# A change to a kernel

A Trainium2 kernel in raw Bass. Each change is traced through the code before it is run; then its result is given, and at the end why.

## The inputs

From the reference program:

~~~python
kernel_name = 'mk_conv_seq_d2_conv_nhwc256_r4_bc0e19'
~~~

The reference program's inputs, by name, type and shape:

~~~text
x: float32 [16, 56, 56, 64]
L0_conv_gamma: float32 [64]
L0_conv_beta: float32 [64]
L1_conv_n1_g: float32 [64]
L1_conv_n1_b: float32 [64]
L1_conv_n2_g: float32 [64]
L1_conv_n2_b: float32 [64]
L1_conv_w1: float32 [2, 8, 8, 8]
L1_conv_b1: float32 [2, 8, 8]
L1_conv_w2: float32 [2, 8, 8, 8]
L1_conv_b2: float32 [2, 8, 8]
L1_conv_mw1: float32 [64, 256]
L1_conv_mb1: float32 [256]
L1_conv_mw2: float32 [256, 64]
L1_conv_mb2: float32 [64]
~~~

## The kernel

This version passes the check below. Parts that the changes do not touch are left out, as marked.

~~~python
from contextlib import ExitStack
import numpy as np
import concourse.bass as bass
from concourse import mybir
F32 = mybir.dt.float32
F32R = mybir.dt.float32r
I32 = mybir.dt.int32
ALU = mybir.AluOpType
ACT = mybir.ActivationFunctionType
AX_X = mybir.AxisListType.X
B, H, W, C = 16, 56, 56, 64
N_TOK = B * H * W
NB = 8
BS = C // NB
HID = 4 * C
KF = H // 2 + 1
PAIRS = B // 2
ROWS = 2 * H
RP = 128
FREE = W * C
WP = W // 2
CH = C // 2
KR = 2 * KF
KHP = (KF + 1) // 2
SPEC = KF * KF
EPS_COV, EPS_LN, LAM = 1e-3, 1e-5, 0.01
HH = HID // 2
RSQRT_GUESS = 1597463007.0
SLICES = 7
SW = W // SLICES
S1, S2, L1, L2, INVW, FIN, B_CHUNKS = 0, 8, 16, 24, 32, 40, 48
A_CHUNKS = 14
BANK_X, BANK_M, BANK_HID = 0, 3, 4
def first(i):
    return i == 0
def last_pair(i):
    return i == PAIRS - 1
L1_DVE = (1, 3, 5, 7)
B_READERS = [("act",)] * B_CHUNKS
# ... lines 40 to 44 left out
def b_done(who, k):
    return sum(who in readers for readers in B_READERS[:k + 1])
B_ACT, B_DVE = (b_done(who, B_CHUNKS - 1) for who in ("act", "dve"))
X_BESIDE = {1: [[0], [], [1], []], 2: [[2], [], [3], []], 3: [[4], [5], [6], []]}
def x_bank(i, k):
    if i == 0:
        return 5 + k % 2
    return BANK_M if i == 1 and k % 2 == 1 else BANK_X
def before_in_bank(banks):
    last = {b: k for k, b in enumerate(banks)}
    out = []
    for k, b in enumerate(banks):
        out.append((last[b], k <= last[b] and b not in banks[:k]))
        last[b] = k
    return out
B_BANK = [(1, 2, 4, 5, 6, 7)[k % 6] if k < L2 else 1 + k % 2 for k in range(B_CHUNKS)]
FIRST_WHITEN = (0, 1, 2, 3, 4, 5, 6)
Y0_DVE = 40
WIDE = 4
ORDER = (4, 0, 1, 2, 3, 5, 6, 7)
WHITEN = (BANK_X,) * 5 + (1, 2)
B_BEFORE = before_in_bank(B_BANK)
def mlp_order(i):
    order = [("n2", 0), ("n2", 1)] if last_pair(i) else [("n2", 0)]
    for s in range(SLICES):
        order += [("hid", s, m, v) for m in range(2) for v in range(2)]
        if last_pair(i):
            order += [("out", s - 2)] * (s > 1) + [("mlp", s - 1)] * (s > 0) + [("n2", s + 2)] * (s < SLICES - 2)
        else:
            order += [("mlp", s - 1)] * (s > 0) + [("n2", s + 1)] * (s < SLICES - 1) + [("out", s - 1)] * (s > 0)
    if last_pair(i):
        return order + [("mlp", SLICES - 1), ("out", SLICES - 2), ("out", SLICES - 1)]
    return order + [("mlp", SLICES - 1), ("out", SLICES - 1)]
def mlp_bank(i, what):
    if what[0] == "hid":
        return BANK_HID + 2 * what[2] + what[3]
    if last_pair(i):
        return {"n2": BANK_X, "mlp": (BANK_M, 2)[what[1] % 2], "out": 1}[what[0]]
    return BANK_X if i == PAIRS - 2 and what == ("out", SLICES - 2) else BANK_M
class MlpChunks:
    def __init__(self, i):
        self.order = mlp_order(i)
        self.at = {what: k for k, what in enumerate(self.order)}
        self.bank = [mlp_bank(i, what) for what in self.order]
        self.before = before_in_bank(self.bank)
        self.act_done = {what: n + 1 for n, what in enumerate(what for what in self.order if what[0] != "out")}
CH_MLP = [MlpChunks(i) for i in range(PAIRS)]
C_CHUNKS = len(CH_MLP[0].order)
C_ACT, C_DVE = len(CH_MLP[0].act_done), SLICES
def out_done(s):
    return s + 1
CONST_COLS = {"ident": 128, "below": C, "minus": C, "f1": KR, "f2": KR, "invw": 112, "invh": 2 * RP,
              "mask1": 256, "mask2": 128}
PARAM_COLS = {"w1": 512, "w2": 256, "mw1": HID, "mw2": 2 * C, "beta": C, "g1": C, "b1": C, "mb2": 1,
              "fb2": 128, "gamma": 1, "g2": 1, "b2": 1, "fb1": 2, "mb1": 2, "g1c": 2, "b1c": 2}
def offsets(cols):
    at, out = 0, {}
    for name, n in cols.items():
        out[name] = (at, at + n)
        at += n
    return out, at
def build(nc, x, consts, params, out):
# ... lines 107 to 110 left out
    with ExitStack() as ctx:
        def sb(name, shape, dtype=F32):
            return ctx.enter_context(nc.sbuf_tensor(name, shape, dtype))
        def sem(name):
            return ctx.enter_context(nc.semaphore(name))
        cst = sb("cst", [128, c_n])
        prm = sb("prm", [128, p_n])
        def cc(name, rows=128):
            return cst[0:rows, c_at[name][0]:c_at[name][1]]
        def pp(name, rows=128):
            return prm[0:rows, p_at[name][0]:p_at[name][1]]
# ... lines 122 to 129 left out
        CW = 130
# ... lines 131 to 148 left out
        psum = ctx.enter_context(nc.psum_tensor("psum", [128, 8, 512], F32))
# ... lines 150 to 179 left out
        DV_IDENT = 3
        DV_GRAM = DV_IDENT + 3
        DV_ROW = DV_GRAM + 1
        DV_NEG = DV_ROW + 2
        DV_COV = DV_NEG + 2
        DV_ELIM = DV_COV + 4 * (C - 1) - 1
        DV_DIAG = DV_ELIM + 3
        DV_W = DV_DIAG + 1 + 3 * 3 + 2
        DV_WY = DV_W + 2
# ... lines 189 to 214 left out
        def quarter(q, cols):
            return slice(q * WP // 4 * cols, (q + 1) * WP // 4 * cols)
        def bc(ap2, n):
            return ap2.unsqueeze(2).broadcast_to((RP, n, C))
        def row(name, n):
            return pp(name, RP).unsqueeze(1).broadcast_to((RP, n, C))
        def half_h(k):
            return h_w[:, :, :, k * WP:(k + 1) * WP]
        def row_h(name):
            return pp(name, RP).unsqueeze(2).broadcast_to((RP, C, W))
        def layer_1_parts(k):
            part, half, b = k // 4, k // 2 % 2, k % 2
            a, z = L1_PARTS[part]
            t = bank[B_BANK[L1 + k]][:, 0:(z - a) * KF]
            return [(o_v[C * b:C * b + C, half, s, a:z, :], t[C * s:C * s + C, :].rearrange("p (k w) -> p k w", w=KF),
                     pp("fb1")[C * s:C * s + C, half:half + 1]) for s in range(2)]
        with nc.Block() as block:
# ... lines 232 to 250 left out
                def load(p):
                    src = x_v[ORDER[p]]
                    sp.dma_start(xin[:], src).then_inc(x_in, 16)
                def store(p, s):
                    sp.wait_ge(c_dve, p * C_DVE + out_done(s))
                    o = out_v[ORDER[p]]
                    for b in range(2):
                        sp.dma_start(o[H * b:H * b + H, s * SW * C:(s + 1) * SW * C],
                                     oslice[C * b:C * b + H, s % 2, :]).then_inc(stored[s % 2], 16)
# ... lines 260 to 288 left out
                def scale_and_bias(i):
                    h3 = h_nat.rearrange("p (c w) -> p c w", w=W)
                    pool.wait_ge(norm1_step, 4 * i + 4)
                    nc.gpsimd.tensor_tensor(h3, h3, row_h("g1"), ALU.mult).then_inc(h_scaled, 1)
                    pool.wait_ge(h_scaled, i)
                    nc.gpsimd.tensor_tensor(h3, h3, row_h("b1"), ALU.add).then_inc(h_ready, 1)
                def first_residual():
                    h3 = h_nat.rearrange("p (c w) -> p c w", w=W)
                    y3, r3 = (t.rearrange("p (w c) -> p w c", c=C) for t in (ybuf[:], rf[0]))
                    pool.wait_ge(norm1_step, 4)
                    nc.gpsimd.tensor_tensor(r3, y3, row("b1", W), ALU.add).then_inc(r_begun, 1)
                    pool.wait_ge(pe_b, S2)
                    nc.gpsimd.tensor_tensor(h3, h3, row_h("g1"), ALU.mult).then_inc(h0_scaled, 1)
                    pool.wait_ge(r_begun, 1)
                    pool.wait_ge(h0_scaled, 1)
                    nc.gpsimd.tensor_tensor(r4[0], r4[0], h_tok, ALU.add).then_inc(r_ready, 1)
                def residual(i):
                    pool.wait_ge(h_ready, i)
                    for k in range(2):
                        ws = slice(k * WP, (k + 1) * WP)
                        if i > 1:
                            pool.wait_ge(c_dve, (i - 2) * C_DVE + out_done(3 + 3 * k))
                        nc.gpsimd.tensor_tensor(r4[i % 2][:, ws], h_tok[:, ws], y4[:, ws], ALU.add).then_inc(r_ready, 1)
                def shrunk_sum(i):
                    for c in range(8):
                        half, k = c // 4, c % 4
                        n = L2_KH[k] * C
                        pool.wait_ge(shrunk, i * 8 + c + 1)
                        yk = y_w[:, half, 8 * k:8 * k + L2_KH[k]]
                        a, b = (m[:, c % L2_BUFS, 0:n].rearrange("p (k b j) -> p k b j", b=2, j=CH) for m in (layer2, clamped))
                        nc.gpsimd.tensor_tensor(yk, a, b, ALU.subtract).then_inc(y_ready, 1)
# ... lines 320 to 330 left out
            def _(dve):
                def rsqrt_newton(r, v, t, link):
                    link(nc.vector.tensor_scalar(r.bitcast(I32), v.bitcast(I32), -0.5, RSQRT_GUESS, ALU.mult, ALU.add))
                    for _ in range(3):
                        link(nc.vector.tensor_tensor(t, r, r, ALU.mult))
                        link(nc.vector.scalar_tensor_tensor(t, v, -0.5, t, ALU.mult, ALU.mult))
                        link(nc.vector.scalar_tensor_tensor(r, t, 1.5, r, ALU.add, ALU.mult))
                def covariance_and_factor():
                    count = [0]
                    def link(ins, wait=True):
                        ins.then_inc(s_dve, 1)
                        count[0] += 1
                        if wait:
                            dve.wait_ge(s_dve, count[0])
# ... lines 345 to 349 left out
                    def centred(t, cols_out, cols_in):
                        n = (cols_in.stop - cols_in.start) // (2 * C)
                        return nc.vector.tensor_tensor(
                            cent[t % 2][0:ROWS, cols_out].rearrange("p (w k) -> p w k", k=CW)[:, :, 1:1 + 2 * C].rearrange("p w (t c) -> p w t c", t=2),
                            xbuf[t % 4][0:ROWS, cols_in].rearrange("p (w t c) -> p w t c", t=2, c=C),
                            pilot[0:ROWS, :].unsqueeze(1).unsqueeze(1).broadcast_to((ROWS, n, 2, C)),
                            ALU.subtract)
                    def centre(t):
                        dve.wait_ge(s_x[t % 4], 16 * (t // 4) + (0 if t % 4 == 0 else 16))
                        if t >= 2:
                            dve.wait_ge(s_gram, t - 1)
                        centred(t, slice(0, WP * CW), slice(0, FREE)).then_inc(s_cent, 1)
# ... lines 362 to 424 left out
                            wy[C * v:C * v + C, C * v:C * v + C].rearrange("p (j h) -> p h j", h=2),
                            wt_ps.rearrange("p (h j) -> p h j", h=2)))
                    assert count[0] == DV_WY
                def folded_weights():
                    dve.wait_ge(s_mlp_ps, 2)
                    nc.vector.tensor_tensor(hbias[:], hb_ps, pp("mb1"), ALU.add).then_inc(s_mlp, 1)
                    nc.vector.scalar_tensor_tensor(mw1s[:], mwm_ps, -float(ROWS) / C, mw1s[:], ALU.mult, ALU.add).then_inc(s_mlp, 1)
                def masked_weights():
                    dve.wait_ge(s_cst, 16)
                    for s in range(2):
                        for h in range(2):
                            cols = slice(256 * s + 128 * h, 256 * s + 128 * h + 128)
                            nc.vector.tensor_tensor(w1s[:, cols], pp("w1")[:, cols], cc("mask1")[:, 128 * s:128 * s + 128],
                                                    ALU.mult).then_inc(s_masked, 1)
                    for h in range(2):
                        nc.vector.tensor_tensor(w2s[:, 128 * h:128 * h + 128], pp("w2")[:, 128 * h:128 * h + 128], cc("mask2"),
                                                ALU.mult).then_inc(s_masked, 1)
                LN_LINKS = (17, 15)
                def stat_w(src, ws):
                    for w in ws:
                        last = nc.vector.bn_stats(stats[:, w, :], src[:, w * C:(w + 1) * C])
                    return last
                def mean_rstd(i, ln, half=None):
                    count = [1]
                    ws = slice(0, W) if half is None else slice(WP * half, WP * half + WP)
                    def link(ins):
                        ins.then_inc(ln_step[ln], 1)
                        count[0] += 1
                        return count[0]
                    def need(n):
                        dve.wait_ge(ln_step[ln], i * LN_LINKS[ln] + n + (LN_LINKS[ln] if half == 1 else 0))
                    need(1)
                    me, ve, mo, vo = (stats[:, ws, j] for j in (1, 2, 4, 5))
                    mean, dev, var, rstd, t = (small[:, 5 * ln + j, ws] for j in range(5))
                    a = link(nc.vector.tensor_tensor(dev, me, mo, ALU.subtract))
                    link(nc.vector.scalar_tensor_tensor(var, ve, C * EPS_LN, vo, ALU.add, ALU.add))
                    if ln == 0:
                        b = link(nc.vector.tensor_tensor(mean, me, mo, ALU.add))
                    need(a)
                    a = link(nc.vector.scalar_tensor_tensor(dev, dev, 0.25, dev, ALU.mult, ALU.mult))
                    if ln == 0:
                        need(b)
                        link(nc.vector.tensor_scalar(mean, mean, 0.5, None, ALU.mult))
                    need(a)
                    need(link(nc.vector.scalar_tensor_tensor(var, var, 1.0 / C, dev, ALU.mult, ALU.add)))
                    rsqrt_newton(rstd, var, t, lambda ins: need(link(ins)))
                    assert count[0] == LN_LINKS[ln]
                def norm_count(i, n):
                    return i * 4 + n
                def half_w(t, k):
                    return t[:, k * WP * C:(k + 1) * WP * C].rearrange("p (w c) -> p w c", c=C)
                def multiply_rstd(i, k):
                    nc.vector.tensor_tensor(half_w(n2, k), half_w(rf[i % 2], k), bc(small[:, 8, k * WP:(k + 1) * WP], WP),
                                            ALU.mult).then_inc(n2_ready, 1)
                def ln1_stats(i, parts):
                    dve.wait_ge(whitened, (i + 1) * 7)
                    for q in parts:
                        last = stat_w(ybuf, range(7 * q, 7 * q + 7))
                        if q == 7:
                            last.then_inc(ln_step[0], 1)
                def ln1_subtract(i, k):
                    ws = slice(k * WP, (k + 1) * WP)
                    if i == 1 and k == 0:
                        dve.wait_ge(r_ready, 1)
                    nc.vector.tensor_tensor(h_tok[:, ws], ybuf[:].rearrange("p (w j h) -> p w j h", j=CH, h=2)[:, ws],
                                            small[:, 0, ws].unsqueeze(2).unsqueeze(2).broadcast_to((RP, WP, CH, 2)),
                                            ALU.subtract).then_inc(norm1_step, 1)
                def ln1_rstd(i, k):
                    dve.wait_ge(norm1_step, norm_count(i, 2 * k + 1))
                    nc.vector.tensor_tensor(half_h(k), half_h(k),
                                            small[:, 3, k * WP:(k + 1) * WP].unsqueeze(1).unsqueeze(1).broadcast_to((RP, CH, 2, WP)),
                                            ALU.mult).then_inc(norm1_step, 1)
                def ln2(i):
                    mean_rstd(i, 1)
                    if i < PAIRS - 2:
                        ev_whiten(i + 2, [0])
                    for k in range(2):
                        multiply_rstd(i, k)
                def ev_whiten(i, ks):
                    if i == 1:
                        dve.wait_ge(r_begun, 1)
                    else:
                        dve.wait_ge(r_ready, 2 * i - 1)
                    for k in ks:
                        dve.wait_ge(pe_a, i * A_CHUNKS + 7 + k + 1)
                        nc.vector.tensor_tensor(
                            ybuf[:, k * 512:(k + 1) * 512].rearrange("p (w c) -> p w c", c=C),
                            bank[WHITEN[k]].rearrange("p (w c) -> p w c", c=C),
                            row("beta", 8), ALU.add).then_inc(whitened, 1)
                def ev_layer_1(i):
                    for k in L1_DVE:
                        dve.wait_ge(pe_b, i * B_CHUNKS + L1 + k + 1)
                        for dst, src, bias in layer_1_parts(k):
                            last = nc.vector.tensor_scalar(dst, src, bias, 0.0, ALU.add, ALU.max)
                        last.then_inc(b_dve, 1)
                def ev_layer_2(i, cs):
                    for c in cs:
                        half, k = c // 4, c % 4
                        dve.wait_ge(pe_b, i * B_CHUNKS + L2 + c + 1)
                        if c >= L2_BUFS or i > 0:
                            dve.wait_ge(y_ready, i * 8 + c - L2_BUFS + 1)
                        n = L2_KH[k] * C
                        nc.vector.tensor_tensor(
                            layer2[:, c % L2_BUFS, 0:n].rearrange("p (k m) -> p k m", m=C),
                            bank[B_BANK[L2 + c]][:, 0:n].rearrange("p (k m) -> p k m", m=C),
                            pp("fb2")[:, C * half:C * half + C].unsqueeze(1).broadcast_to((128, n // C, C)),
                            ALU.add).then_inc(b_dve, 1)
                        dve.wait_ge(b_dve, i * B_DVE + b_done("dve", L2 + c))
                        nc.vector.tensor_scalar(clamped[:, c % L2_BUFS, 0:n], layer2[:, c % L2_BUFS, 0:n], LAM, -LAM,
                                                ALU.min, ALU.max).then_inc(shrunk, 1)
                def ev_mlp(i, s):
                    k = CH_MLP[i].at["out", s]
                    dve.wait_ge(pe_c, i * C_CHUNKS + k + 1)
                    uses = 4 if s % 2 == 0 else 3
                    if s >= 2 or i > 0:
                        dve.wait_ge(stored[s % 2], 32 * (i * uses + s // 2))
                    nc.vector.tensor_tensor(
                        oslice[:, s % 2, :].rearrange("p (w h j) -> p w h j", h=2, j=CH),
                        bank[CH_MLP[i].bank[k]].rearrange("p (w h j) -> p w h j", h=2, j=CH),
                        rf[i % 2][:, s * SW * C:(s + 1) * SW * C].rearrange("p (w j h) -> p w h j", h=2, j=CH),
                        ALU.add).then_inc(c_dve, 1)
                def ev_inv_h(i, ks):
                    for k in ks:
                        if k == 0:
                            dve.wait_ge(r_ready, 2 * i + 1)
                        dve.wait_ge(pe_b, i * B_CHUNKS + FIN + k + 1)
                        q, h, c2 = k // 4, k // 2 % 2, k % 2
                        r = rf[i % 2].rearrange("p (w d j h) -> p w d j h", j=CH // 2, d=2, h=2)[:, q * WP:(q + 1) * WP, c2, :, h]
                        nc.vector.tensor_tensor(r, bank[B_BANK[FIN + k]][:, 0:7 * C].rearrange("p (w j) -> p w j", w=WP),
                                                r, ALU.add).then_inc(b_dve, 1)
                def ln2_stats(i, k):
                    dve.wait_ge(b_dve, i * B_DVE + b_done("dve", FIN + 4 * (k // 4) + 3))
                    last = stat_w(rf[i % 2], range(7 * k, 7 * k + 7))
                    if k == 7 or k == 3 and last_pair(i):
                        last.then_inc(ln_step[1], 1)
                def step(i, ahead, behind):
                    def slice_(s, e0, e1, e2, e3):
                        e0()
                        e1()
                        e2()
                        if behind and s > 0:
                            ev_mlp(i - 1, s - 1)
                        e3()
                    def next_(what, *args):
                        if ahead:
                            what(i + 1, *args)
                    if behind:
                        ln2_stats(i - 1, 4)
                        if i > 1:
                            ev_mlp(i - 2, SLICES - 1)
                        for k in range(5, 8):
                            ln2_stats(i - 1, k)
                        ln2(i - 1)
                    next_(ev_whiten, [1] if behind else [0, 1])
                    ev_layer_1(i)
                    if i == 0:
                        folded_weights()
                    slice_(0, lambda: next_(ev_whiten, [2, 3, 4]), lambda: next_(ev_whiten, [5]),
                           lambda: next_(ev_whiten, [6]), lambda: next_(ln1_stats, [0]))
                    slice_(1, lambda: ev_layer_2(i, [0]), lambda: (ev_layer_2(i, [1]), next_(ln1_stats, [1])),
                           lambda: ev_layer_2(i, [2]), lambda: (ev_layer_2(i, [3]), next_(ln1_stats, [2])))
                    slice_(2, lambda: (ev_layer_2(i, [4]), next_(ln1_stats, [3])),
                           lambda: (ev_layer_2(i, [5]), next_(ln1_stats, [4])),
                           lambda: ev_layer_2(i, [6]), lambda: (ev_layer_2(i, [7]), next_(ln1_stats, [5])))
                    slice_(3, lambda: next_(ln1_stats, [6, 7]), lambda: next_(mean_rstd, 0),
                           lambda: next_(ln1_subtract, 0), lambda: None)
                    slice_(4, lambda: next_(ln1_rstd, 0), lambda: next_(ln1_subtract, 1), lambda: None,
                           lambda: next_(ln1_rstd, 1))
                    slice_(5, lambda: ev_inv_h(i, [0, 1]), lambda: None, lambda: ev_inv_h(i, [2, 3]), lambda: None)
                    if ahead:
                        slice_(6, lambda: ev_inv_h(i, [4, 5]), lambda: (ln2_stats(i, 0), ln2_stats(i, 1)),
                               lambda: ev_inv_h(i, [6, 7]), lambda: (ln2_stats(i, 2), ln2_stats(i, 3)))
                def last_mlp(i):
                    for k in range(4):
                        ln2_stats(i, k)
                    ev_inv_h(i, [4, 5])
                    mean_rstd(i, 1, 0)
                    multiply_rstd(i, 0)
                    ev_mlp(i - 1, SLICES - 2)
                    ev_inv_h(i, [6, 7])
                    ev_mlp(i - 1, SLICES - 1)
                    for k in range(4, 8):
                        ln2_stats(i, k)
                    mean_rstd(i, 1, 1)
                    multiply_rstd(i, 1)
                    for s in range(SLICES):
                        ev_mlp(i, s)
                def first_h():
                    for k in range(7):
                        dve.wait_ge(whitened, k + 1)
                        last = stat_w(ybuf, range(8 * k, 8 * k + 8))
                    last.then_inc(ln_step[0], 1)
                    mean_rstd(0, 0)
                    late, early = slice(Y0_DVE, W), slice(0, Y0_DVE)
                    nc.vector.scalar_tensor_tensor(small[:, 4, late], small[:, 0, late], -1.0, small[:, 3, late],
                                                   ALU.mult, ALU.mult).then_inc(h0_shift, 1)
                    y4 = ybuf[:].rearrange("p (w j h) -> p w j h", j=CH, h=2)
                    mean, rstd = (small[:, j, early].unsqueeze(2).unsqueeze(2).broadcast_to((RP, Y0_DVE, CH, 2)) for j in (0, 3))
                    nc.vector.tensor_tensor(h_tok[:, early], y4[:, early], mean, ALU.subtract).then_inc(h0_sub, 1)
                    dve.wait_ge(h0_sub, 1)
                    nc.vector.tensor_tensor(h_tok[:, early], h_tok[:, early], rstd, ALU.mult).then_inc(norm1_step, 2)
                    masked_weights()
                covariance_and_factor()
                first_h()
                step(0, True, False)
                for i in range(1, PAIRS - 1):
                    step(i, True, True)
                step(PAIRS - 1, False, True)
                last_mlp(PAIRS - 1)
            @block.tensor
            def _(pe):
                def covariance():
                    pe.wait_ge(s_ones, 1)
                    pe.wait_ge(s_first[0], 16)
                    nc.tensor.matmul(pil, pilot_w[:], xin[:, 0:C], start=True, stop=True).then_inc(s_pilot, 1)
                    def gram_tile(t):
                        for w in range(WP):
                            if t in (0, PAIRS - 1) and w % 7 == 0 and w < 21:
                                pe.wait_ge(s_cent_part, w // 7 + (1 if t == 0 else 4))
                            if w == (21 if t in (0, PAIRS - 1) else 0):
                                pe.wait_ge(s_cent, t + 1)
                            pair = cent[t % 2][0:ROWS, w * CW:w * CW + CW]
                            if t < WIDE:
                                last = nc.tensor.matmul(gram, pair[:, 1:1 + 2 * C], pair, start=(t == 0 and w == 0), stop=False,
                                                        skip_group_check=True)
                                continue
                            for v in range(2):
                                cols = slice(v * (C + 1), (v + 1) * (C + 1))
                                last = nc.tensor.matmul(gram[C * v:C * v + C, cols], pair[:, 1 + C * v:1 + C * v + C], pair[:, cols],
                                                        start=False, stop=False, skip_group_check=True)
                        last.then_inc(s_gram, 1)
                    for t in range(PAIRS):
                        gram_tile(t)
                        if t == 0:
                            pe.wait_ge(s_beta, 16)
# ... lines 660 to 670 left out
                def mean_column():
                    pe.wait_ge(s_dve, DV_COV)
                    nc.tensor.matmul(mcol_ps, rowd[:, 2 * C:4 * C], ident[0:1, 0:1], start=True, stop=True).then_inc(s_negm, 1)
                def beta_rows(k):
                    nc.tensor.matmul(bank[FIRST_WHITEN[k]], one_row[:],
                                     beta_row[:].unsqueeze(1).broadcast_to((1, 8, C)), start=True, stop=False,
                                     skip_group_check=True)
                def folded_weights():
                    pe.wait_ge(s_mw1, 1)
                    pe.wait_ge(a_act, 2 * 7)
                    for m in range(2):
                        last = nc.tensor.matmul(hb_ps[:, m:m + 1], pp("mw1", C)[:, HH * m:HH * m + HH], pp("b2", C),
                                                start=True, stop=True)
                    last.then_inc(s_mlp_ps, 1)
                    nc.tensor.matmul(mwm_ps, pilot_w[0:C, :], mw1s[0:C, :], start=True, stop=True).then_inc(s_mlp_ps, 1)
# ... lines 686 to 698 left out
                            mean_column()
                    pe.wait_ge(s_dve, DV_ELIM)
                    for k in (5, 6):
                        beta_rows(k)
                    pe.wait_ge(s_negm, 2)
                    pe.wait_ge(s_dve, DV_W)
                    nc.tensor.transpose(wt_ps, ediag[:], ident[0:C, 0:C]).then_inc(s_pe, 1)
                def free_b(i, k):
                    j, earlier = B_BEFORE[k]
                    if earlier:
                        if B_BANK[k] >= BANK_HID and i > 1:
                            pe.wait_ge(c_act, (i - 2) * C_ACT + CH_MLP[i - 2].act_done["hid", SLICES - 1, 1, 1])
                        if i == 0:
                            return bank[B_BANK[k]]
                        i = i - 1
                    if "act" in B_READERS[j]:
                        pe.wait_ge(b_act, i * B_ACT + b_done("act", j))
                    if "dve" in B_READERS[j]:
                        pe.wait_ge(b_dve, i * B_DVE + b_done("dve", j))
                    return bank[B_BANK[k]]
                def free_c(i, what):
                    mine = CH_MLP[i]
                    j, earlier = mine.before[mine.at[what]]
                    if not earlier:
                        if mine.order[j][0] == "out":
                            pe.wait_ge(c_dve, i * C_DVE + out_done(mine.order[j][1]))
                        else:
                            pe.wait_ge(c_act, i * C_ACT + mine.act_done[mine.order[j]])
                    elif what[0] == "hid" and last_pair(i):
                        pe.wait_ge(c_act, (i - 1) * C_ACT + CH_MLP[i - 1].act_done["hid", SLICES - 1, what[2], what[3]])
                    elif what[0] == "n2" and last_pair(i):
                        pe.wait_ge(c_dve, (i - 1) * C_DVE + out_done(SLICES - 2))
                    elif i > 0:
                        pe.wait_ge(c_act, i * C_ACT)
                        pe.wait_ge(c_dve, i * C_DVE)
                        if last_pair(i):
                            pe.wait_ge(b_dve, PAIRS * B_DVE)
                    return bank[mine.bank[mine.at[what]]]
                def transpose_x(i, ks):
                    if 0 in ks:
                        pe.wait_ge(*((x_in, 16 * i) if i > 0 else (s_x[0], 16)))
                    for k in ks:
                        if i == 0:
                            if k == 1:
                                pe.wait_ge(s_pilot_sb, 1)
                            if k > 1:
                                pe.wait_ge(a_act, k - 1)
                        elif i == 1:
                            pe.wait_ge(*((whitened, 1 + 3 * k) if k < 2 else (a_act, 7 + k - 1)))
                        elif k > 0:
                            pe.wait_ge(a_act, i * 7 + k)
                        elif i > 1:
                            pe.wait_ge(whitened, (i - 1) * 7 + 5)
                        t = bank[x_bank(i, k)]
                        for j in range(4):
                            w = 4 * k + j
                            last = nc.tensor.transpose(t[:, j * ROWS:(j + 1) * ROWS], xin[:, w * 128:w * 128 + 128],
                                                       ident[0:ROWS, 0:ROWS])
                        last.then_inc(pe_a, 1)
                def whiten(i, ks):
                    pe.wait_ge(*((a_act, i * 7 + 7) if i > 0 else (x0_ready, 1)))
                    for k in ks:
                        if i > 0 and 0 < k < 5:
                            pe.wait_ge(whitened, i * 7 + k)
                        t = bank[(WHITEN if i > 0 else FIRST_WHITEN)[k]]
                        for j in range(4):
                            w = 4 * k + j
                            last = nc.tensor.matmul(t[:, j * 128:(j + 1) * 128], xT[:, w * RP:(w + 1) * RP],
                                                    wy[:], start=(i > 0), stop=True, skip_group_check=(i == 0))
                        last.then_inc(pe_a, 1)
                def dft_h(i):
                    if i == 0:
                        pe.wait_ge(norm1_step, 4)
                    else:
                        pe.wait_ge(h_ready, i)
                    for k in range(0, 8, 2):
                        if i > 1 and k == 4:
                            mlp_out(i - 2, SLICES - 1)
                        if i > 1 and k == 6:
                            turn_out(i - 2, SLICES - 1)
                        t = [free_b(i, S1 + k + b) for b in range(2)]
                        for j in range(8):
                            for b in range(2):
                                for h in range(2):
                                    one = nc.tensor.matmul(t[b][C * h:C * h + H, j * KR:(j + 1) * KR],
                                                           h_w[C * b:C * b + H, 4 * k + j, h, :], cc("f1")[C * b:C * b + H, :],
                                                           start=True, stop=True)
                                if j == 7:
                                    one.then_inc(pe_b, 1)
                def dft_w(i):
                    pe.wait_ge(b_act, i * B_ACT + b_done("act", S2 - 1))
                    for k in range(0, 8, 2):
                        t = [free_b(i, S2 + k + h) for h in range(2)]
                        n = min(8, KF - 4 * k)
                        for j in range(n):
                            at = (4 * k + j) * 128
                            for h in range(2):
                                for b in range(2):
                                    one = nc.tensor.matmul(t[h][C * b:C * b + C, j * KR:(j + 1) * KR],
                                                           u_r[C * h:C * h + H, at + C * b:at + C * b + C], cc("f2")[C * h:C * h + H, :],
                                                           start=True, stop=True)
                                if j == n - 1:
                                    one.then_inc(pe_b, 1)
                def layer_1(i):
                    if i == 0:
                        pe.wait_ge(s_masked, 6)
                    for k in range(0, 8, 2):
                        part, half = k // 4, k // 2 % 2
                        pe.wait_ge(b_act, i * B_ACT + b_done("act", S2 + 3 if part == 0 else L1 - 1))
                        a, z = L1_PARTS[part]
                        t = [free_b(i, L1 + k + b) for b in range(2)]
                        for s in range(2):
                            for b in range(2):
                                one = nc.tensor.matmul(t[b][:, 0:(z - a) * KF],
                                                       w1s[C * b:C * b + C, 256 * s + 128 * half:256 * s + 128 * half + 128],
                                                       p_v[C * b:C * b + C, s, half, a:z, :].rearrange("p k w -> p (k w)"),
                                                       start=(s == 0), stop=(s == 1))
                                if s == 1:
                                    one.then_inc(pe_b, 1)
                def layer_2(i, c):
                    half, k = c // 4, c % 4
                    if c < 2 and i < PAIRS - 1:
                        pe.wait_ge(whitened, (i + 1) * 7 + 6 + c)
                    t = free_b(i, L2 + c)
                    for j in range(L2_KH[k]):
                        at = (half * KF + 8 * k + j) * KR
                        for r in range(2):
                            last = nc.tensor.matmul(t[C * r:C * r + C, j * C:j * C + C], o_g[:, at:at + C],
                                                    w2s[:, 128 * half + C * r:128 * half + C * r + C],
                                                    start=True, stop=True)
                    last.then_inc(pe_b, 1)
                def inv_w(i, ks):
                    for k in ks:
                        pe.wait_ge(y_ready, i * 8 + 4 * (k // 4) + 4)
                        t = free_b(i, INVW + k)
                        for j in range(4):
                            last = nc.tensor.matmul(t[:, j * 112:j * 112 + 112], y_v[:, 4 * k + j, :], cc("invw"),
                                                    start=True, stop=True)
                        last.then_inc(pe_b, 1)
                def inv_h(i, k):
                    q, h = k // 2, k % 2
                    pe.wait_ge(b_act, i * B_ACT + b_done("act", INVW + 4 * h + 3))
                    t = [free_b(i, FIN + 2 * k + d) for d in range(2)]
                    for m in range(2):
                        g = g_v[:, m, h, q * WP:(q + 1) * WP, :].rearrange("p w j -> p (w j)")
                        for d in range(2):
                            rows = slice(C * d, C * d + KR)
                            one = nc.tensor.matmul(t[d][:, 0:7 * C], cc("invh")[rows, RP * m:RP * m + RP], g[rows],
                                                   start=(m == 0), stop=(m == 1))
                            if m == 1:
                                one.then_inc(pe_b, 1)
                def transpose_n(i, s):
                    if s == 0:
                        pe.wait_ge(n2_ready, 2 * i + 1)
                    if s == 3:
                        pe.wait_ge(n2_ready, 2 * i + 2)
                    t = free_c(i, ("n2", s))
                    for j in range(4):
                        w = 4 * s + j
                        last = nc.tensor.transpose(t[:, j * RP:(j + 1) * RP], n2[:, w * 128:w * 128 + 128], ident)
                    last.then_inc(pe_c, 1)
                def mlp_in(i, s):
                    pe.wait_ge(c_act, i * C_ACT + CH_MLP[i].act_done["n2", s])
                    for m, v in ((0, 0), (0, 1), (1, 0), (1, 1)):
                        t = free_c(i, ("hid", s, m, v))
                        nc.tensor.matmul(t[:, 0:4 * ROWS], mw1s[C * v:C * v + C, HH * m:HH * m + HH],
                                         n2T[C * v:C * v + C, s % 2, :], start=True, stop=True).then_inc(pe_c, 1)
                def mlp_out(i, s):
                    t = free_c(i, ("mlp", s))
                    pe.wait_ge(c_act, i * C_ACT + CH_MLP[i].act_done["hid", s, 1, 1])
                    for m in range(2):
                        for v in range(2):
                            last = nc.tensor.matmul(t[C * v:C * v + C, 0:4 * ROWS], pp("mw2")[:, C * m:C * m + C],
                                                    hid[:, s % 2, m, v, :], start=(m == 0), stop=(m == 1))
                    last.then_inc(pe_c, 1)
                def turn_out(i, s):
                    t = free_c(i, ("out", s))
                    pe.wait_ge(c_act, i * C_ACT + CH_MLP[i].act_done["mlp", s])
                    for w in range(SW // 2):
                        last = nc.tensor.transpose(t[:, w * 128:w * 128 + 128], mlp_t[:, w * RP:(w + 1) * RP], ident)
                    last.then_inc(pe_c, 1)
                def mlp(i, s, fill):
                    mlp_in(i, s)
                    if s > 0:
                        mlp_out(i, s - 1)
                    fill(0)
                    fill(1)
                    if s < SLICES - 1:
                        transpose_n(i, s + 1)
                    fill(2)
                    if s > 0:
                        turn_out(i, s - 1)
                    fill(3)
                def step(i, ahead, ahead2, behind):
                    def slice_(s, fill):
                        if behind:
                            mlp(i - 1, s, fill)
                        else:
                            for j in range(4):
                                fill(j)
                    def whiten_next(j):
                        if ahead and j < 3:
                            whiten(i + 1, [4 + j])
                    def and_x(s, what):
                        def both(j):
                            what(j)
                            if ahead2:
                                transpose_x(i + 2, X_BESIDE[s][j])
                        return both
                    dft_h(i)
                    if ahead:
                        whiten(i + 1, [0])
                    dft_w(i)
                    if ahead:
                        whiten(i + 1, [1])
                    layer_1(i)
                    if i == 0:
                        folded_weights()
                    if ahead:
                        whiten(i + 1, [2])
                    pe.wait_ge(b_act, i * B_ACT + b_done("act", L2 - 1))
                    pe.wait_ge(b_dve, i * B_DVE + b_done("dve", L2 - 1))
                    if behind:
                        transpose_n(i - 1, 0)
                    if ahead:
                        whiten(i + 1, [3])
                    slice_(0, whiten_next)
                    slice_(1, and_x(1, lambda j: layer_2(i, j)))
                    slice_(2, and_x(2, lambda j: layer_2(i, 4 + j)))
                    slice_(3, and_x(3, lambda j: inv_w(i, [j])))
                    slice_(4, lambda j: inv_w(i, [4 + j]))
                    if behind:
                        mlp_in(i - 1, 5)
                        mlp_out(i - 1, 4)
                    inv_h(i, 0)
                    if behind:
                        transpose_n(i - 1, 6)
                    inv_h(i, 1)
                    if behind:
                        turn_out(i - 1, 4)
                        mlp_in(i - 1, 6)
                    inv_h(i, 2)
                    if behind:
                        mlp_out(i - 1, 5)
                    if not ahead:
                        turn_out(i - 1, 5)
                        mlp_out(i - 1, 6)
                    inv_h(i, 3)
                    if behind:
                        turn_out(i - 1, 5 if ahead else 6)
                def last_mlp(i):
                    transpose_n(i, 0)
                    transpose_n(i, 1)
                    for s in range(SLICES):
                        mlp_in(i, s)
                        if s > 1:
                            turn_out(i, s - 2)
                        if s > 0:
                            mlp_out(i, s - 1)
                        if s < SLICES - 2:
                            transpose_n(i, s + 2)
                    mlp_out(i, SLICES - 1)
                    turn_out(i, SLICES - 2)
                    turn_out(i, SLICES - 1)
                covariance()
                factor()
                pe.wait_ge(s_cst, 16)
                pe.wait_ge(s_prm, 16)
                pe.wait_ge(s_dve, DV_WY)
                pe.wait_ge(s_ones, MEMSETS)
                whiten(0, range(7))
                transpose_x(1, range(7))
                step(0, True, True, False)
                for i in range(1, PAIRS - 2):
                    step(i, True, True, True)
                step(PAIRS - 2, True, False, True)
                step(PAIRS - 1, False, False, True)
                last_mlp(PAIRS - 1)
            @block.scalar
            def _(act):
                def ev_x(i, ks):
                    for k in ks:
                        act.wait_ge(pe_a, i * A_CHUNKS + k + 1)
                        nc.scalar.activation(xT_v[:, 4 * k:4 * k + 4], bank[x_bank(i, k)][:, 0:4 * ROWS].rearrange("p (w b r) -> p w b r", b=2, r=H),
                                             ACT.Identity, bias=negm[:]).then_inc(a_act, 1)
                def ev_dft_h(i):
                    for k in range(8):
                        if i > 1 and k == 4:
                            ev_mlp_t(i - 2, SLICES - 1)
                        act.wait_ge(pe_b, i * B_CHUNKS + S1 + k + 1)
                        js = slice(8 * (k // 2), 8 * (k // 2) + 8)
                        nc.scalar.copy(u_v[:, :, k % 2, :, js], bank[B_BANK[S1 + k]][0:C + H, 0:8 * KR].rearrange(
                            "p (j k s) -> p k s j", j=8, s=2)).then_inc(b_act, 1)
                def ev_dft_w(i):
                    for k in range(8):
                        act.wait_ge(pe_b, i * B_CHUNKS + S2 + k + 1)
                        h, n = k % 2, min(8, KF - 8 * (k // 2))
                        t = bank[B_BANK[S2 + k]][:, 0:n * KR].rearrange("p (k s w) -> p s k w", s=2, w=KF)
                        out = p_v[:, :, h, 8 * (k // 2):8 * (k // 2) + n, :]
                        if i > 0:
                            nc.scalar.copy(out, t).then_inc(b_act, 1)
                            continue
                        last = nc.scalar.activation(out, t, ACT.Identity, scale=pp("g1c")[:, h:h + 1])
                        if k < 2:
                            last.then_inc(p_first, 1)
                            act.wait_ge(p_first, k + 1)
                            last = nc.scalar.activation(out[:, 0, 0, 0:1], t[:, 0, 0, 0:1], ACT.Identity,
                                                        bias=b1_dc[:, h:h + 1], scale=pp("g1c")[:, h:h + 1])
                        last.then_inc(b_act, 1)
                def ev_layer_1(i):
                    for k in range(8):
                        if k not in L1_DVE:
                            act.wait_ge(pe_b, i * B_CHUNKS + L1 + k + 1)
                            for dst, src, bias in layer_1_parts(k):
                                last = nc.scalar.activation(dst, src, ACT.Relu, bias=bias)
                            last.then_inc(b_act, 1)
                def ev_inv_w(i, ks):
                    for k in ks:
                        act.wait_ge(pe_b, i * B_CHUNKS + INVW + k + 1)
                        nc.scalar.copy(g_v[:, :, k // 4, :, 4 * (k % 4):4 * (k % 4) + 4],
                                       bank[B_BANK[INVW + k]][:, 0:448].rearrange("p (j w m) -> p m w j", j=4, m=2)).then_inc(b_act, 1)
                def ev_n2(i, s):
                    k = CH_MLP[i].at["n2", s]
                    act.wait_ge(pe_c, i * C_CHUNKS + k + 1)
                    if s > 1:
                        act.wait_ge(pe_c, i * C_CHUNKS + CH_MLP[i].at["hid", s - 2, 1, 1] + 1)
                    nc.scalar.copy(n2T[:, s % 2, :].rearrange("p (w b r) -> p w b r", b=2, r=H), bank[CH_MLP[i].bank[k]].rearrange(
                        "p (w b r) -> p w b r", b=2, r=C)[:, :, :, 0:H]).then_inc(c_act, 1)
                def gelu(i, s, m):
                    for v in range(2):
                        k = CH_MLP[i].at["hid", s, m, v]
                        act.wait_ge(pe_c, i * C_CHUNKS + k + 1)
                        nc.scalar.activation(hid[:, s % 2, m, v, :], bank[CH_MLP[i].bank[k]][:, 0:4 * ROWS], ACT.Gelu,
                                             bias=hbias[:, m:m + 1]).then_inc(c_act, 1)
                def ev_mlp_t(i, s):
                    k = CH_MLP[i].at["mlp", s]
                    act.wait_ge(pe_c, i * C_CHUNKS + k + 1)
                    if s > 0:
                        act.wait_ge(pe_c, i * C_CHUNKS + CH_MLP[i].at["out", s - 1] + 1)
                    nc.scalar.activation(mlp_t_v, bank[CH_MLP[i].bank[k]][:, 0:4 * ROWS].rearrange("p (w b r) -> p w b r", b=2, r=H), ACT.Identity,
                                         bias=pp("mb2")).then_inc(c_act, 1)
                def last_mlp(i):
                    ev_mlp_t(i - 1, SLICES - 1)
                    ev_n2(i, 0)
                    ev_n2(i, 1)
                    for s in range(SLICES):
                        gelu(i, s, 0)
                        gelu(i, s, 1)
                        if s > 0:
                            ev_mlp_t(i, s - 1)
                        if s < SLICES - 2:
                            ev_n2(i, s + 2)
                    ev_mlp_t(i, SLICES - 1)
                def mlp(i, s, fill):
                    gelu(i, s, 0)
                    gelu(i, s, 1)
                    if s > 0:
                        ev_mlp_t(i, s - 1)
                    fill(0)
                    fill(1)
                    if s < SLICES - 1:
                        ev_n2(i, s + 1)
                    fill(2)
                    fill(3)
                def step(i, ahead2, behind):
                    def slice_(s, fill):
                        if behind:
                            mlp(i - 1, s, fill)
                        else:
                            for j in range(4):
                                fill(j)
                    def x_next(s, j):
                        if ahead2:
                            ev_x(i + 2, X_BESIDE[s][j])
                    def first_inv_w(j):
                        ev_inv_w(i, [j])
                        x_next(3, j)
                    ev_dft_h(i)
                    ev_dft_w(i)
                    ev_layer_1(i)
                    if behind:
                        ev_n2(i - 1, 0)
                    slice_(0, lambda j: None)
                    slice_(1, lambda j: x_next(1, j))
                    slice_(2, lambda j: x_next(2, j))
                    slice_(3, first_inv_w)
                    slice_(4, lambda j: ev_inv_w(i, [4 + j]))
                    slice_(5, lambda j: None)
                    slice_(6, lambda j: None)
                act.wait_ge(s_ones, MEMSETS + 2)
                for k in range(7):
# ... lines 1090 to 1121 left out
MEMSETS = 8
# ... lines 1123 to 1127 left out
    def put(name, m):
        c[:m.shape[0], at[name][0]:at[name][1]] = m.reshape(m.shape[0], -1)
# ... lines 1130 to 1173 left out
def layout(i):
    at, n = offsets(PARAM_COLS)
    p = np.zeros((128, n), np.float32)
    def put(name, m):
        p[:m.shape[0], at[name][0]:at[name][1]] = m.reshape(m.shape[0], -1)
    def rows(v):
        return np.broadcast_to(v.reshape(1, -1), (128, v.size))
    def mix(v):
        return v.reshape(2, CH, -1).transpose(1, 0, 2).reshape(v.shape)
    G = CH // BS
# ... lines 1184 to 1198 left out
    put("mw1", np.tile(mix(i["L1_conv_mw1"]), (2, 1)))
# ... lines 1200 to 1203 left out
    put("mb2", np.tile(i["L1_conv_mb2"], 2).reshape(128, 1))
# ... lines 1205 to 1214 left out
    put("g2", np.tile(mix(i["L1_conv_n2_g"]), 2).reshape(128, 1))
    put("b2", np.tile(mix(i["L1_conv_n2_b"]), 2).reshape(128, 1))
# ... lines 1217 to 1220 left out
def kernel(**inputs):
    import numpy as _np
    import concourse.bacc as _bacc
    from concourse.bass_utils import run_bass_kernel_spmd as _run
    i = {k: _np.asarray(v) for k, v in inputs.items()}
    arrays = {"x_dram": _np.ascontiguousarray(i["x"]), "consts_dram": constants(), "params_dram": layout(i)}
    nc = _bacc.Bacc("TRN2", target_bir_lowering=False, num_devices=1)
    aps = {k: nc.dram_tensor(k, v.shape, F32, kind="ExternalInput").ap() for k, v in arrays.items()}
    out = nc.dram_tensor("out_dram", (B, H, W, C), F32, kind="ExternalOutput").ap()
    build(nc, aps["x_dram"], aps["consts_dram"], aps["params_dram"], out)
    r = _run(nc, [arrays], core_ids=[0])
    return r.results[0]["out_dram"]
~~~

## The check

Each version is built for the chip and then run in the instruction-level simulator with its race detector on. The run must end, and the outputs must be finite and agree with the reference within bounds. A version can fail by a data race, a semaphore race, a deadlock, NaN or inf, wrong values, a read of memory that it has not written, or a refusal by the build. The simulator fills memory that was never written with NaN and refuses most reads of bytes that still belong to an earlier tile. The race detector takes semaphore waits and drains, with what follows from them, as order. Queue order serves between TensorE's matmuls and transposes, except in the row-tile case below; on another engine it does not order a compute instruction's write after an earlier compute instruction's read, whatever the distance. It also counts as data races, when nothing orders them, two engines on one PSUM bank and 32-partition quadrant, reads included; two matmuls from different row tiles of one tiling mode into one bank and quadrant; and two Pool instructions in which different Q7 cores both read or both write the same 16 partitions, the cores being counted from each operand's start partition. A wait on an engine's compute instruction covers its earlier compute instructions. Most reads of SBUF or PSUM bytes last written under another tensor's name are refused, padding included.

## Change 1, to the kernel above

~~~diff
--- before.py
+++ after.py
@@ -498,8 +498,9 @@
                     mean_rstd(i, 1)
                     if i < PAIRS - 2:
                         ev_whiten(i + 2, [0])
-                    for k in range(2):
-                        multiply_rstd(i, k)
+                    if i > 0:
+                        ev_mlp(i - 1, SLICES - 1)
+                    multiply_rstd(i, 0)
                 def ev_whiten(i, ks):
                     if i == 1:
                         dve.wait_ge(r_begun, 1)
@@ -569,18 +570,19 @@
                         if ahead:
                             what(i + 1, *args)
                     if behind:
-                        ln2_stats(i - 1, 4)
-                        if i > 1:
-                            ev_mlp(i - 2, SLICES - 1)
-                        for k in range(5, 8):
+                        for k in range(4, 8):
                             ln2_stats(i - 1, k)
                         ln2(i - 1)
+                    def second_half():
+                        if behind:
+                            multiply_rstd(i - 1, 1)
+                        next_(ln1_stats, [0])
                     next_(ev_whiten, [1] if behind else [0, 1])
                     ev_layer_1(i)
                     if i == 0:
                         folded_weights()
                     slice_(0, lambda: next_(ev_whiten, [2, 3, 4]), lambda: next_(ev_whiten, [5]),
-                           lambda: next_(ev_whiten, [6]), lambda: next_(ln1_stats, [0]))
+                           lambda: next_(ev_whiten, [6]), second_half)
                     slice_(1, lambda: ev_layer_2(i, [0]), lambda: (ev_layer_2(i, [1]), next_(ln1_stats, [1])),
                            lambda: ev_layer_2(i, [2]), lambda: (ev_layer_2(i, [3]), next_(ln1_stats, [2])))
                     slice_(2, lambda: (ev_layer_2(i, [4]), next_(ln1_stats, [3])),
~~~

### Trace

1. The diff, hunk by hunk.
 - Hunk 1, `ln2(i)`: after `mean_rstd(i, 1)` and `ev_whiten(i + 2, [0])` it adds `ev_mlp(i - 1, SLICES - 1)` for i > 0, and keeps only `multiply_rstd(i, 0)`. It touches bank 3, `oslice`, `rf`, `n2`, `pe_c`, `stored`, `c_dve`, `n2_ready`.
 - Hunk 2, Vector `step`: `ev_mlp(i - 2, SLICES - 1)` is removed from between `ln2_stats(i - 1, 4)` and the remaining statistics. The loop becomes `range(4, 8)`. `second_half` is added.
 - Hunk 2 continued: the last part of `slice_(0, ...)` becomes `second_half`, which runs `multiply_rstd(i - 1, 1)` and then `next_(ln1_stats, [0])`.

2. Call counts. Old step i ran `ev_mlp(i - 2, 6)` for i > 1. New step i calls `ln2(i - 1)`, which runs `ev_mlp(i - 2, 6)` when i - 1 > 0, so the set of calls is the same. Step 1 has none, step 2 has `ev_mlp(0, 6)`, and step 7 has `ev_mlp(5, 6)`. Slice 6 of pair 6 stays in `last_mlp`. The `c_dve` totals agree. Only the position changes: it moves behind the statistics, `mean_rstd` and `ev_whiten`.

3. `multiply_rstd(i - 1, 1)`: does the tensor engine read the second half of `n2` before it is written? `transpose_n(i, s)` takes column groups `4 * s` to `4 * s + 3` of 128 columns, two tokens each. The first half holds 28 tokens, groups 0 to 13. s = 0, 1, 2 read groups 0 to 11. s = 3 reads 12 to 15 and waits `n2_ready, 2 * i + 2`. Per pair the increments remain half 0 then half 1, so that wait closes it.

4. Does that late multiply form a cycle with the tensor queue? For pair i - 1, `transpose_n(i - 1, 3)` is issued in slice 2. The multiply comes after `ev_whiten(i + 1, [6])`, whose matmuls are the third fill of slice 0. Every tensor chunk that the multiply stands behind on the Vector queue is issued before tensor slice 2. No cycle arises here.

5. Are the inputs of the late multiply still intact? It reads `small[:, 8]`. `mean_rstd(i + 1, 0)` in slice 3 writes rows 0 to 4 only. The next write of row 8 is in the next step, with Vector self-waits such as `dve.wait_ge(b_dve, i * B_DVE + b_done("dve", L2 + c))` in between, and these cover the earlier read.
 It also reads `rf[(i - 1) % 2]`. The next writer is Pool `residual(i + 1)`, whose wait for k = 0 is c_dve at (i - 1) * 7 + 4. `ev_mlp(i - 1, 3)` gives that value in slice 4, after the multiply. The k = 1 wait is later still. Both hold.

6. Write after read on `n2` half 1: `transpose_n(i - 2, 6)` is the last old reader. `ev_mlp(i - 2, 5)` waits on `pe_c` for the `out` chunk of slice 5, which is issued after it on the tensor queue. That wait comes before the multiply, so this is ordered.

7. Now the moved `ev_mlp`. What does the Vector queue have to pass before it? In step 2 the order is `ln2_stats(1, 4..7)`, `mean_rstd(1, 1)`, `ev_whiten(3, [0])`, `ev_mlp(0, 6)`. The guard `if i < PAIRS - 2` with i = 1 is 1 < 6, so `ev_whiten(3, [0])` is issued.
 - Its first wait, since i is not 1, is `dve.wait_ge(r_ready, 2 * i - 1)`, which is `r_ready >= 5`.

8. Who brings `r_ready` to 5? `first_residual` gives 1. `residual(1)` adds two, to 3, with no `c_dve` wait because `if i > 1` is false. `residual(2)` adds two, to 5.
 - Its lines: `pool.wait_ge(c_dve, (i - 2) * C_DVE + out_done(3 + 3 * k))`. For i = 2 and k = 0 this is 0 + out_done(3) = 4. For k = 1 it is out_done(6) = 7.
 - So the fifth increment needs `c_dve >= 7`.

9. Who brings `c_dve` to 7? Each `ev_mlp` adds one. Step 1 runs slices s = 1 to 6 with `ev_mlp(0, s - 1)`, so `ev_mlp(0, 0)` to `ev_mlp(0, 5)` and `c_dve` = 6. Slice 6 is included because step 1 has `ahead` true.
 - The seventh is `ev_mlp(0, 6)`, which now stands behind `ev_whiten(3, [0])` on the same Vector queue.
 - The Vector engine waits for `r_ready >= 5`, Pool waits for `c_dve >= 7`, and the instruction that would supply 7 is behind the Vector wait. The cycle closes.

10. Could another instruction break it? The printed increments of `c_dve` are only in `ev_mlp`. Those of `r_ready` are only in `first_residual` and `residual`. Some Pool sequencing lines are left out, but no order of the Pool calls removes the k = 1 wait, and without `residual(2)` the count stops at 3. In the old order `ev_mlp(0, 6)` came before `ln2(1)`, and its `pe_c` chunk comes from `turn_out(0, 6)` inside `dft_h(2)`, so it could finish first.

11. Do the tensor engine or the stores give relief? `turn_out(0, 6)` may well complete, but that only makes the blocked `ev_mlp(0, 6)` ready. The Vector sequencer takes its waits in program order, and a ready later instruction does not pass an unmet wait. The store for slice 6 likewise waits on `c_dve` 7.

12. Is anything wrong before step 2? In step 1, `ln2(0)` adds no `ev_mlp`. Its `ev_whiten(2, [0])` waits `r_ready >= 3`, supplied by `residual(1)`, which has no `c_dve` wait. The split multiply was checked in steps 3 to 6. Nothing is met earlier.

13. Weighing. The split of `multiply_rstd` holds. The move of `ev_mlp(i - 2, 6)` behind `ev_whiten(i + 1, [0])` makes a circular wait between Vector and Pool in step 2, on every schedule. The forecast is that the run stops there without finishing.

Verdict before the run: it deadlocks (chance of passing: 2 in 100).

### Result

The version deadlocked.

~~~text
DeadlockException: Deadlock detected!
simulate(): machine quiescent with 44 timeline(s) still parked — deadlock:
  core 0 I-100: parked on SemWait { wait: SyncWait { sync_type: semaphore, id: 142, ant_name: Some("c_dve"), wait_mode: sem_ge_imm, wait_value: Some(7), wait_reg: None }, receive_overhead_ns: 0 }
  core 0 I-10496: parked on SemWait { wait: SyncWait { sync_type: semaphore, id: 135, ant_name: Some("pe_b"), wait_mode: sem_ge_imm, wait_value: Some(113), wait_reg: None }, receive_overhead_ns: 8 }
  core 0 I-1693: parked on SemWait { wait: SyncWait { sync_type: semaphore, id: 153, ant_name: Some("r_ready"), wait_mode: sem_ge_imm, wait_value: Some(5), wait_reg: None }, receive_overhead_ns: 11 }
[cut]
~~~

## Trying a fix

Steps 7 to 9 found it. `I-1693` is `ev_whiten(3, [0])` at `r_ready` 5; `c_dve` 7 fits `residual(2)` and slice 6's store. The `pe_b` 113 wait, 2 * 48 + 16 + 1, is Scalar's `ev_layer_1(2)`, held behind it. `ev_mlp` must precede `ev_whiten` in `ln2`.

~~~diff
--- before.py
+++ after.py
@@ -497,8 +497,8 @@
                 def ln2(i):
                     mean_rstd(i, 1)
+                    if i > 0:
+                        ev_mlp(i - 1, SLICES - 1)
                     if i < PAIRS - 2:
                         ev_whiten(i + 2, [0])
-                    if i > 0:
-                        ev_mlp(i - 1, SLICES - 1)
                     multiply_rstd(i, 0)
                 def ev_whiten(i, ks):
~~~

`ev_mlp(0, 6)` needs only its `pe_c` chunk and earlier stores, so `c_dve` reaches 7, Pool ends `residual(2)` and `r_ready` reaches 5. Counts stay the same. The move behind the statistics and `mean_rstd` and the later second multiply remain; the `pe_c` wait in `ev_mlp` still precedes that multiply's write of `n2`. The remaining risk is a hazard in left-out lines that the deadlock hid, which seems small. Chance of passing: 92 in 100.

The patched version passed the check.

The run confirms that the cycle is gone and that nothing behind it fails; the patched version was not run on a chip. The patch cures the fault. It gives up only the place of `ev_mlp` behind `ev_whiten`; its place behind the statistics and `mean_rstd` stays. "`ev_mlp` must precede `ev_whiten` in `ln2`" is too narrow: a call in the Vector `step`, before `ln2(i - 1)`, would break the cycle as well.

## Why change 1 failed

The deciding rule comes from the code: the supplier of a semaphore value stood behind a wait that depends on it. Before the change, `ev_mlp(i - 2, SLICES - 1)` ran between the statistics, ahead of `ln2` and its whitening, so the supplier came first. The Trainium skill's page "TensorE: Matmul & The Clock Gate" gives VectorE a strict FIFO queue, so a chip would hang too (not run).

The trace in hindsight. The forecast before the run was right. Steps 7 to 9 decided it, and they hold. Step 10 touched left-out Pool lines, but its argument holds for any order of the printed Pool functions. The result confirms that the run reached step 2, as step 12 expected. The split `multiply_rstd` of steps 3 to 6 remains in the patched version, which passes and so agrees with those steps.

To carry over. When a semaphore-raising call moves later on an in-order queue, list every wait it now stands behind and follow each supplier through the other engines, to see whether one needs the count that the moved call raises.
